# A change to a kernel

A Trainium2 kernel in raw Bass. Each change is traced through the code before it is run; then its result is given, and at the end why.

## The inputs

From the reference program:

~~~python
kernel_name = 'mk_cond_resid_d4_seqx_r8_717b29'
~~~

The reference program's inputs, by name, type and shape:

~~~text
x: float32 [32, 32, 512]
itok_B_0_15: int32 [32]
itok_B_0_2: int32 [32]
itok_B_3_7: int32 [32]
itok_Bx16_0_63: int32 [32, 16]
itok_B_207_1644: int32 [32]
L0_cond_weights: float32 [16, 32, 32]
L1_cond_W: float32 [512, 512]
L1_cond_lora_A: float32 [5, 512, 32]
L1_cond_lora_B_w: float32 [512, 32]
L2_cond_weight: float32 [8, 512, 512]
L3_cond_Wq: float32 [4096, 512]
L3_cond_Wk: float32 [1024, 512]
L3_cond_Wv: float32 [1024, 512]
L3_cond_Wo: float32 [512, 4096]
L3_cond_q_norm_w: float32 [128]
L3_cond_k_norm_w: float32 [128]
L3_cond_k_cache: float32 [64, 32, 8, 128]
L3_cond_v_cache: float32 [64, 32, 8, 128]
~~~

## The kernel

This version passes the check below. Parts that the changes do not touch are left out, as marked.

~~~python
from contextlib import ExitStack
import concourse.bass as bass
import numpy as np
from concourse import mybir
F32 = mybir.dt.float32
F32R = mybir.dt.float32r
I32 = mybir.dt.int32
ALU = mybir.AluOpType
ACT = mybir.ActivationFunctionType
AX_X = mybir.AxisListType.X
P = 128
BANK = 512
B, S, H = 32, 32, 512
TOK = B * S
TT = TOK // P
BT = P // S
KC = H // P
# ... lines 18 to 21 left out
D, HQ, HK = 128, 32, 8
REP = HQ // HK
QW = REP * D
WE = QW + 2 * D
QK = QW + D
PAGES, PS, NPP = 64, 32, 16
L = NPP * PS
KEYS = L + S
NCH = L // P
PPT = P // PS
QS = REP * S
PG = NPP + 1
POOL_PAGES = 6
# ... lines 35 to 37 left out
HALF = D // 2
# ... lines 39 to 44 left out
def f32(ap):
    return ap.bitcast(F32)
class Bench:
    def __init__(self, nc, ctx, prefix):
        self.nc, self.ctx, self.prefix = nc, ctx, prefix
    def sb(self, name, shape, dt=F32):
        return self.ctx.enter_context(self.nc.sbuf_tensor(f"{self.prefix}_{name}", shape, dt))
    def psum(self, name, shape):
        return self.ctx.enter_context(self.nc.psum_tensor(f"{self.prefix}_{name}", shape, F32))
    def sem(self, name):
        return self.ctx.enter_context(self.nc.semaphore(f"{self.prefix}_{name}"))
def three_pass(pe, out, w_hi, w_lo, x_hi, x_lo, first, last):
    pe.matmul(out, w_lo, x_hi, start=first, stop=False)
    pe.matmul(out, w_hi, x_lo, start=False, stop=False)
    return pe.matmul(out, w_hi, x_hi, start=False, stop=last)
def stage_layers(nc, inp, ident, xT_hi, xT_lo, tabs, len_i, x, spare_a, spare_b, wn0, w_in, x3_d):
    with ExitStack() as ctx:
        m = Bench(nc, ctx, "lay")
        room = tabs[:].rearrange("p a t d -> p (a t d)")
# ... lines 64 to 86 left out
        inv = m.sb("inv", [P, HALF])
# ... lines 88 to 94 left out
        ps = [m.psum(f"ps{i}", [P, BANK]) for i in range(8)]
# ... lines 96 to 173 left out
        with nc.Block() as block:
            @block.sync
            def _(sp):
# ... lines 177 to 179 left out
                for i in range(2):
                    half = slice(i * TT // 2, (i + 1) * TT // 2)
# ... lines 182 to 202 left out
            def _(pool):
# ... lines 204 to 218 left out
                lo, hi = slice(0, HALF), slice(HALF, D)
                def table(i, half, values, weights):
# ... lines 221 to 228 left out
            def _(pe):
# ... lines 230 to 232 left out
                for n, u in enumerate(uses):
                    kind, i = u
                    bank = ps[n % 8]
# ... lines 236 to 284 left out
            def _(act):
# ... lines 286 to 292 left out
                for i, u in enumerate(uses):
                    bank, kind, j = ps[i % 8], *u
# ... lines 295 to 324 left out
            def _(dve):
# ... lines 326 to 375 left out
                for i, u in enumerate(uses):
                    bank, kind, j = ps[i % 8], *u
# ... lines 378 to 426 left out
def pages_of(nc, table, b, first, count, engine):
    return nc.values_load_multi_w_load_instructions(table[0:1, bass.ds(b * NPP + first, count)], engines=[engine],
                                                    min_val=0, max_val=PAGES - 1,
                                                    skip_runtime_bounds_check_because=IN_RANGE)[1]
# ... lines 431 to 437 left out
def load_value_page(eng, inp, tile, j, page, sem):
    v_pages = inp["L3_cond_v_cache"].rearrange("g s h d -> g s (h d)")
    r = slice(j % PPT * PS, (j % PPT + 1) * PS)
    eng.dma_start(tile[r, j // PPT, :], v_pages[bass.ds(page, 1)].rearrange("a s c -> (a s) c")).then_inc(sem, 16)
def load_head(eng, inp, c, tile, sem):
    src = inp["wqkv_t"][bass.ds(c, 1)].rearrange("a (k p) e -> p (a k) e", p=P)
    eng.dma_start(tile, src).then_inc(sem, 16)
def stage_project(nc, inp, ident, xT_hi, xT_lo, tabs, wn0, w_in0, table, q0, kT0, vc0, kq_in0, v_in0, q_d, k_d, v_d):
    with ExitStack() as ctx:
        m = Bench(nc, ctx, "prj")
        wn = [wn0, m.sb("wn1", [P, KC, WE])]
# ... lines 449 to 461 left out
        ps = [m.psum(f"ps{i}", [P, 2 * BANK]) for i in range(2)]
        pt = m.psum("pt", [P, 2 * BANK])
        w_in = [w_in0, m.sem("w_in1")]
# ... lines 465 to 473 left out
        normed = m.sem("normed")
        pool_step = m.sem("pool_step")
        turned = m.sem("turned")
# ... lines 477 to 481 left out
        UNROLL = 2 * TT
# ... lines 483 to 491 left out
        with nc.Block() as block:
            @block.sync
            def _(sp):
                sp.sem_inc(stage_free, 2)
                load_head(sp, inp, 1, wn[1][:], w_in[1])
                sp.dma_start(table[:], inp["itok_Bx16_0_63"].rearrange("(a b) j -> a (b j)", a=1)).then_inc(ids_in, 16)
                sp.wait_ge(ids_in, 16)
                def body(it, j, tail):
                    n, c, t, slot = it * UNROLL + j, it * 2 + j // TT, j % TT, j // TT
# ... lines 501 to 507 left out
                    sp.dma_start(q_d[tile, bass.ds(c, 1)].rearrange("b a d x -> d (b a) x"),
                                 qst[j % 2][:, :, 0:QS]).then_inc(stored, 16)
                    sp.dma_start(k_d[tile, :, bass.ds(c * S, S)].rearrange("b d x -> d b x"),
                                 qst[j % 2][:, :, QS:ST]).then_inc(stored, 16)
                    sp.wait_ge(v_staged, n + 1)
                    sp.dma_start(v_d[t, :, bass.ds(c * D, D)], vst[j % 4][:]).then_inc(stored, 16)
# ... lines 514 to 527 left out
            def _(pe):
                def multiply(j):
                    t, slot = j % TT, j // TT % 2
# ... lines 531 to 539 left out
                def body(it, j, tail):
                    n, c, t, slot = it * UNROLL + j, it * 2 + j // TT, j % TT, j // TT
                    if not (tail and j >= UNROLL - 2):
                        pe.wait_ge(roped, n + 1)
                        pe.wait_ge(v_staged, n + 1)
                        if t == TT - 2:
                            pe.wait_ge(w_lo_done, (c + 2) * KC)
                        multiply(j + 2)
                    pe.wait_ge(normed, n + 1)
                    pe.wait_ge(q_staged, n + 2)
                    for h in range(REP + 1):
                        o = pt[:, h * P:(h + 1) * P]
                        last = pe.transpose(o, qn[j % 2][:, h * P:(h + 1) * P], ident[:])
                    last.then_inc(turned, 1)
                loop(pe, body)
            @block.scalar
            def _(act):
                act.sem_inc(q_staged, 2)
                act.wait_ge(w_in[0], 16)
                for k in range(KC):
                    act.activation(wt_hi[0][:, k, :], wn[0][:, k, :], ACT.Copy).then_inc(w_hi_done, 1)
                def squares(j, n):
# ... lines 562 to 564 left out
                    act.activation(sq[j % 2][:, 0:QW], ps[j % 2][:, 0:QW], ACT.Square).then_inc(q_squared, 1)
                    act.wait_ge(k_roped, n + 1)
                    act.activation(sq[j % 2][:, QW:QK], ps[j % 2][:, QW:QK], ACT.Square).then_inc(squared, 1)
                    if not isinstance(n, int) or n >= 4:
                        act.wait_ge(stage_free, n - 1)
                    act.activation(vst[j % 4][:], ps[j % 2][:, QK:WE], ACT.Copy).then_inc(v_staged, 1)
                squares(0, 0)
                squares(1, 1)
                def body(it, j, tail):
                    n, c, t, slot = it * UNROLL + j, it * 2 + j // TT, j % TT, j // TT
                    if split_at(t, tail and slot == 1):
                        if t == 0:
                            act.wait_ge(w_in[1 - slot], (it + 1 + slot) * 16)
                        k = t // 2
                        act.activation(wt_hi[1 - slot][:, k, :], wn[1 - slot][:, k, :], ACT.Copy).then_inc(w_hi_done, 1)
                    if not (tail and j >= UNROLL - 2):
                        squares(j + 2, n + 2)
                    act.wait_ge(turned, n + 1)
# ... lines 583 to 586 left out
                    act.activation(qst[j % 2][:, :, QS:ST], k_src, ACT.Copy).then_inc(q_staged, 1)
                loop(act, body)
            @block.vector
            def _(dve):
                v = nc.vector
                def split_lo(k, slot, done):
                    dve.wait_ge(w_hi_done, done)
                    v.tensor_tensor(wt_lo[slot][:, k, :], wn[slot][:, k, :], f32(wt_hi[slot][:, k, :]),
                                    ALU.subtract).then_inc(w_lo_done, 1)
                for k in range(KC):
                    split_lo(k, 0, k + 1)
                def rope(j, n):
                    t, s = j % TT, j % 2
                    dve.wait_ge(mm_done, n + 1)
                    if not isinstance(n, int) or n >= 2:
                        dve.wait_ge(normed, n - 1)
# ... lines 603 to 605 left out
                    lo, hi = slice(0, HALF), slice(HALF, D)
# ... lines 607 to 609 left out
                    v.tensor_tensor(tb[s][:, QW + HALF:QK], k[:, lo], sn_k[:, t, hi], ALU.mult).then_inc(k_roped, 1)
# ... lines 611 to 613 left out
                    v.tensor_tensor(b[:, :, hi], q[:, :, lo], sn_q[:, t:t + 1, hi].broadcast_to([P, REP, HALF]), ALU.mult).then_inc(roped, 1)
# ... lines 615 to 618 left out
                def body(it, j, tail):
                    n, c, t, slot = it * UNROLL + j, it * 2 + j // TT, j % TT, j // TT
                    if split_at(t, tail and slot == 1):
                        k = t // 2
                        split_lo(k, 1 - slot, (c + 1) * KC + k + 1)
                    if not (tail and j >= UNROLL - 2):
                        rope(j + 2, n + 2)
                loop(dve, body)
            @block.gpsimd
            def _(pool):
                g = nc.gpsimd
                g.memset(power[:], -0.5)
                g.memset(floor[:], D * EPS).then_inc(pool_step, 1)
                pool.wait_ge(pool_step, 1)
                def body(it, j, tail):
                    n, s = it * UNROLL + j, j % 2
                    pool.wait_ge(roped, n + 1)
                    g.tensor_tensor(ta[s][:], ta[s][:], tb[s][:], ALU.add).then_inc(pool_step, 1)
                    pool.wait_ge(reduced, n + 1)
                    pool.wait_ge(q_staged, n + 1)
                    g.tensor_tensor(rs[s][:], ss[s][:], floor[:], ALU.add).then_inc(pool_step, 1)
                    pool.wait_ge(pool_step, n * 3 + 3)
                    g.tensor_tensor(rstd[s][:], rs[s][:], power[:], ALU.pow).then_inc(pool_step, 1)
                    pool.wait_ge(pool_step, n * 3 + 4)
                    r = rstd[s][:].rearrange("p (h a) -> p h a", a=1).broadcast_to([P, REP + 1, D])
                    rows = lambda x: x[s][:].rearrange("p (h d) -> p h d", h=REP + 1)
                    g.tensor_tensor(rows(qn), rows(ta), r, ALU.mult).then_inc(normed, 1)
                loop(pool, body)
SL = 8
# ... lines 648 to 654 stand in the diff
    SPLITS = 4
    EARLY = 7
    with ExitStack() as ctx:
        m = Bench(nc, ctx, "att")
        PA = (PG + 1) // 2
        KA, KB = PA * PS, (PG - PA) * PS
        PAD = 2 * KA
# ... lines 662 to 687 stand in the diff
        k_hi_done = m.sem("k_hi_done")
        q_hi_done = m.sem("q_hi_done")
        k_split = m.sem("k_split")
        q_split = m.sem("q_split")
        v_pool_in = [m.sem(f"v_pool_in{i}") for i in range(2)]
        numbered = m.sem("numbered")
        padded = m.sem("padded")
        masked = m.sem("masked")
        may_reduce = m.sem("may_reduce")
        scored = m.sem("scored")
# ... lines 698 to 717 stand in the diff
                load_value_page(eng, inp, vc[slot], j, pages[j], v_in[slot])
        with nc.Block() as block:
            @block.sync
# ... lines 721 to 728 stand in the diff
                    load_wo(sp, inp, i, wo[i], wo_in[i])
                def body(it, tail):
                    for slot in range(2):
                        b = it * 2 + slot
                        if not tail:
                            pages = pages_of(nc, table, b + 2, 0, NPP, mybir.EngineType.SP)
                            sp.wait_ge(q_split, (b + 1) * HK)
                            sp.wait_ge(k_split, (b + 1) * HK)
                            load_keys(sp, b + 2, slot, pages)
                            sp.wait_ge(valued, (b + 1) * HK)
                            load_values(sp, b + 2, slot, pages)
                        sp.wait_ge(o_staged, (b + 1) * (HK // GROUP) + 2)
                        sp.dma_start(o_d[bass.ds(b, 1)].rearrange("a d x -> (a d) x"),
                                     ost[slot][:].rearrange("p h x -> p (h x)")).then_inc(o_stored[slot], 16)
# ... lines 743 to 748 stand in the diff
            @block.gpsimd
            def _(pool):
                g = nc.gpsimd
                g.iota(key_no[:, 0:L], pattern=[[1, L]], base=0, channel_multiplier=0,
                       allow_small_or_imprecise_dtypes=True).then_inc(numbered, 1)
                g.memset(key_no[:, L:KEYS], -1.0).then_inc(numbered, 1)
                g.memset(key_no[:, KEYS:PAD], MASKED).then_inc(numbered, 1)
                pages0 = pages_of(nc, table, 0, NPP - POOL_PAGES, POOL_PAGES, mybir.EngineType.Pool)
                def load_first(pages):
                    for i in pages:
                        load_value_page(pool, inp, vc[0], NPP - POOL_PAGES + i, pages0[i], v_pool_in[0])
                def split(j, n):
                    pool.wait_ge(k_hi_done, n + 1)
                    g.tensor_tensor(k_lo[j % SPLITS][:], kT[j // HK % 2][:, :, j % HK, :], f32(k_hi[j % SPLITS][:]),
                                    ALU.subtract).then_inc(k_split, 1)
                def body(it, j, first, tail):
                    split(j, it * UNROLL + j)
                    i = (j % HK + 1) % HK
                    b = j // HK + (i < 1)
                    if i < POOL_PAGES and not (first and b < 1) and not (tail and b >= 2):
                        page, = pages_of(nc, table, it * 2 + b, NPP - POOL_PAGES + i, 1, mybir.EngineType.Pool)
                        if not (first and b < 2):
                            pool.wait_ge(valued, (it * 2 + b - 1) * HK)
                        load_value_page(pool, inp, vc[b % 2], NPP - POOL_PAGES + i, page, v_pool_in[b % 2])
                for j in range(UNROLL):
                    body(0, j, True, False)
                    if j in (1, 2):
                        load_first(range((j - 1) * POOL_PAGES // 2, j * POOL_PAGES // 2))
                with pool.Fori(1, B // 2 - 1) as it:
                    for j in range(UNROLL):
                        body(it, j, False, False)
                for j in range(UNROLL):
# ... lines 781 to 841 stand in the diff
                for j in range(UNROLL):
                    body(B // 2 - 1, j, True)
            @block.vector
            def _(dve):
                v = nc.vector
# ... lines 847 to 908 stand in the diff
                with dve.Fori(0, B // 2 - 1) as it:
                    for j in range(UNROLL):
                        body(it, j, False)
                for j in range(UNROLL):
                    body(B // 2 - 1, j, True)
# ... lines 914 to 929 stand in the diff
                    if j % HK == 0:
                        act.wait_ge(kq_in[j // HK % 2], (it + j // UNROLL + 1) * 16 * (PG + 1))
# ... lines 932 to 956 stand in the diff
                                       po[g % 2][:].rearrange("p (h q) -> p h q", h=GROUP), ACT.Copy).then_inc(o_staged, 1)
                with act.Fori(0, B // 2 - 1) as it:
                    for j in range(UNROLL):
# ... lines 960 to 966 stand in the diff
    UNROLL = 2 * Q
    CS = CH // SL
    WG = 2
    with ExitStack() as ctx:
        m = Bench(nc, ctx, "out")
        wt_hi = m.sb("wt_hi", [P, CH, H], F32R)
        wt_lo = m.sb("wt_lo", [P, CH, H], F32R)
# ... lines 974 to 984 stand in the diff
        unit_done = m.sem("unit_done")
        summed = m.sem("summed")
        stored = [m.sem(f"stored{i}") for i in range(2)]
        with nc.Block() as block:
            @block.sync
            def _(sp):
                def load_o(it, i):
# ... lines 992 to 997 stand in the diff
                load_o(0, 0)
                for s in range(2, SL):
                    sp.wait_ge(w_hi, (s - 1) * CS // WG)
                    sp.wait_ge(w_lo, (s - 1) * CS // WG)
                    load_wo(sp, inp, s, wn[s % 2], w_in[s % 2])
                    if s == 3:
                        load_o(0, 1)
                def store(t, s):
                    sp.wait_ge(summed, t + 1)
                    sp.dma_start(out_d[bass.ds(t, 1)].rearrange("a p h -> (a p) h"), y[s]).then_inc(stored[s], 16)
                def body(it, i, first, tail):
                    u = it * UNROLL + i
                    if not (tail and i + 2 >= UNROLL):
                        sp.wait_ge(o_lo_done, u + 1)
                        if (i + 2) % Q == 0 and not (first and i + 2 == Q):
                            sp.wait_ge(summed, it * 2 + (i + 2) // Q - 1)
                        load_o(it, i + 2)
                    if i % Q == 1 and not (first and i == 1):
                        store(it * 2 + i // Q - 1, (i // Q + 1) % 2)
# ... lines 1017 to 1027 left out
            def _(pe):
                def body(it, i, tail):
                    u, q = it * UNROLL + i, i % Q
                    pe.wait_ge(o_lo_done, u + 1)
                    if isinstance(it, int) and i < Q:
                        pe.wait_ge(w_lo, (q + 1) * CQ // WG)
                    if q == 0 and not (isinstance(it, int) and it == 0):
                        pe.wait_ge(summed, it * 2 + i // Q - 1)
                    for c in range(CQ):
                        w = q * CQ + c
                        last = three_pass(pe, py[i // Q][:], o_hi[i % 2][:, c, :], o_lo[i % 2][:, c, :], wt_hi[:, w, :],
                                          wt_lo[:, w, :], w == 0, w == CH - 1)
                    last.then_inc(unit_done, 1)
                for i in range(UNROLL):
                    body(0, i, False)
                with pe.Fori(1, TT // 2) as it:
                    for i in range(UNROLL):
                        body(it, i, False)
            @block.scalar
            def _(act):
                def split_w(q):
                    for c in range(q * CQ, (q + 1) * CQ, WG):
                        s = c // CS
                        act.wait_ge(w_in[s % 2], 16 * (s // 2 + 1))
# ... lines 1052 to 1058 stand in the diff
                    dst = o_hi[i % 2][:].rearrange("p c (b t) -> p c b t", b=BT)
                    act.activation(dst, src, ACT.Copy).then_inc(o_hi_done, 1)
                for i in range(UNROLL):
                    if i < Q:
# ... lines 1063 to 1068 stand in the diff
            def _(dve):
                v = nc.vector
                def split_w(q):
                    for c in range(q * CQ, (q + 1) * CQ, WG):
                        s = c // CS
                        dve.wait_ge(w_hi, c // WG + 1)
                        v.tensor_tensor(wt_lo[:, c:c + WG, :], wn[s % 2][:, c % CS:c % CS + WG, :],
                                        f32(wt_hi[:, c:c + WG, :]), ALU.subtract).then_inc(w_lo, 1)
# ... lines 1077 to 1082 left out
                def body(it, i, peeled):
                    u = it * UNROLL + i
                    dve.wait_ge(o_hi_done, u + 1)
                    src = o_n[i % 2][:].rearrange("p b (c t) -> p c b t", c=CQ)
                    dst = o_lo[i % 2][:].rearrange("p c (b t) -> p c b t", b=BT)
                    hi = f32(o_hi[i % 2][:]).rearrange("p c (b t) -> p c b t", b=BT)
                    v.tensor_tensor(dst, src, hi, ALU.subtract).then_inc(o_lo_done, 1)
                    if i == 1 and not peeled:
                        add(it * 2 - 1, 1, it - 1, isinstance(it, int))
                    if i == Q + 1:
                        add(it * 2, 0, it, peeled)
# ... lines 1094 to 1099 left out
                with dve.Fori(2, TT // 2) as it:
                    for i in range(UNROLL):
                        body(it, i, False)
                add(TT - 1, 1, TT // 2 - 1, False)
def program(nc, inp, out):
    x3_d = nc.dram_tensor("x3_scratch", [TT, P, H], F32).ap()
    q_d = nc.dram_tensor("q_scratch", [B, HK, D, QS], F32).ap()
# ... lines 1107 to 1112 stand in the diff
        room_a = m.sb("room_a", [P, PG * HK * PS])
        room_b = m.sb("room_b", [P, NCH * HK * D])
        x = room_a[:, 0:TT * H].rearrange("p (t h) -> p t h", t=TT)
        wn0 = room_b[:, 0:KC * WE].rearrange("p (k e) -> p k e", k=KC)
        kT0 = room_a[:].rearrange("p (j h t) -> p j h t", j=PG, h=HK)
        vc0 = room_b[:].rearrange("p (c x) -> p c x", c=NCH)
        q0 = m.sb("q0", [P, HK, QS])
        kq_in0, v_in0 = m.sem("kq_in0"), m.sem("v_in0")
        table = m.sb("table", [1, B * NPP], I32)
        len_i = m.sb("len_i", [P, B], I32)
        with ExitStack() as early:
            e = Bench(nc, early, "early")
            xT_hi = e.sb("xT_hi", [P, KC, TOK], F32R)
            xT_lo = e.sb("xT_lo", [P, KC, TOK], F32R)
            tabs = e.sb("tabs", [P, 4, TT, D])
            w_in = e.sem("w_in")
            stage_layers(nc, inp, ident, xT_hi, xT_lo, tabs, len_i, x, q0[:].rearrange("p h q -> p (h q)"), room_b[:, KC * WE:], wn0, w_in, x3_d)
            stage_project(nc, inp, ident, xT_hi, xT_lo, tabs, wn0, w_in, table, q0, kT0, vc0, kq_in0, v_in0, q_d, k_d, v_d)
# ... lines 1131 to 1138 stand in the diff
def inverse_frequencies():
    return (np.float32(1.0) / np.power(np.float32(THETA), np.arange(0, D, 2, dtype=np.float32) / np.float32(D))).astype(np.float32)
def laid_out(inputs):
    a = {n: np.asarray(inputs[n]) for n in INPUTS}
    heads = lambda n: a[n].reshape(HK, -1, H)
# ... lines 1144 to 1166 left out
~~~

## The check

Each version is built for the chip and then run in the instruction-level simulator with its race detector on. The run must end, and the outputs must be finite and agree with the reference within bounds. A version can fail by a data race, a semaphore race, a deadlock, NaN or inf, wrong values, a read of memory that it has not written, or a refusal by the build. The simulator fills memory that was never written with NaN and refuses most reads of bytes that still belong to an earlier tile.

## Change 1, to the kernel above

~~~diff
--- before.py
+++ after.py
@@ -648,7 +648,7 @@
 def load_wo(eng, inp, s, tile, sem):
     w = HQ * D // SL
     eng.dma_start(tile[:], inp["wo_t"][s * w:(s + 1) * w].rearrange("(c p) o -> p c o", p=P)).then_inc(sem, 16)
-def stage_attend(nc, inp, ident, table, len_i, wo, wo_in, q0, kT0, vc0, kq_in0, v_in0, q_d, k_d, v_d, o_d):
+def stage_attend(nc, inp, ident, table, len_i, wo, wo_in, q0, kT0, vc0, kq_in0, v_in0, q_d, k_d, v_d, o_d, inv_d):
     GROUP = 4
     UNROLL = 2 * HK
     AHEAD = 4
@@ -662,26 +662,27 @@
         kT = [kT0, m.sb("kT1", [P, PG, HK, PS])]
         k_hi = [m.sb(f"k_hi{i}", [P, PG, PS], F32R) for i in range(SPLITS)]
         k_lo = [m.sb(f"k_lo{i}", [P, PG, PS], F32R) for i in range(SPLITS)]
-        q_hi = [m.sb(f"q_hi{i}", [P, QS], F32R) for i in range(SPLITS)]
-        q_lo = [m.sb(f"q_lo{i}", [P, QS], F32R) for i in range(SPLITS)]
+        q_hi = [m.sb(f"q_hi{i}", [P, GROUP, QS], F32R) for i in range(2)]
+        q_lo = [m.sb(f"q_lo{i}", [P, GROUP, QS], F32R) for i in range(2)]
         vc = [vc0, m.sb("vc1", [P, NCH, HK * D])]
         q = [q0, m.sb("q1", [P, HK, QS])]
-        vn = [m.sb(f"vn{i}", [S, HK * D]) for i in range(2)]
+        vz = [m.sb(f"vz{i}", [P, HK // GROUP, GROUP, D]) for i in range(2)]
         lens = m.sb("lens", [P, B])
         key_no = m.sb("key_no", [P, PAD])
         mask = [m.sb(f"mask{i}", [P, PAD]) for i in range(2)]
         neg = [m.sb(f"neg{i}", [P, PAD]) for i in range(2)]
         nmax = [m.sb(f"nmax{i}", [P, 1]) for i in range(2)]
-        prob = [m.sb(f"prob{i}", [P, KEYS]) for i in range(2)]
-        total = [m.sb(f"total{i}", [P, 1]) for i in range(2)]
-        inv = [m.sb(f"inv{i}", [P, 1]) for i in range(2)]
-        pT = [m.sb(f"pT{i}", [P, NCH + 1, P]) for i in range(2)]
+        prob = [m.sb(f"prob{i}", [P, GROUP, KEYS]) for i in range(2)]
+        pn = [m.sb(f"pn{i}", [P, GROUP, S]) for i in range(2)]
+        total = [m.sb(f"total{i}", [P, HK]) for i in range(2)]
+        inv = m.sb("inv", [P, B * HK])
+        invT = m.sb("invT", [P, 2, P])
+        pT = [m.sb(f"pT{i}", [P, NCH, P]) for i in range(2)]
+        pnT = [m.sb(f"pnT{i}", [P, P]) for i in range(2)]
         ost = [m.sb(f"ost{i}", [P, HK, P]) for i in range(2)]
         ps = [m.psum(f"ps{i}", [P, 2, BANK]) for i in range(2)]
-        pa = m.psum("pa", [P, BANK])
-        pb = m.psum("pb", [P, BANK])
+        pt = [m.psum(f"pt{i}", [P, BANK]) for i in range(2)]
         po = [m.psum(f"po{i}", [P, BANK]) for i in range(2)]
-        NA = 2
         lens_ready = m.sem("lens_ready")
         kq_in = [kq_in0, m.sem("kq_in1")]
         v_in = [v_in0, m.sem("v_in1")]
@@ -698,20 +699,31 @@
         maxed = m.sem("maxed")
         exped = m.sem("exped")
         inverted = m.sem("inverted")
-        normed = m.sem("normed")
-        turned_a = m.sem("turned_a")
-        turned_b = m.sem("turned_b")
-        out_a = m.sem("out_a")
-        out_b = m.sem("out_b")
+        turned = m.sem("turned")
+        new_turned = m.sem("new_turned")
+        inv_turned = m.sem("inv_turned")
+        kept = m.sem("kept")
+        new_kept = m.sem("new_kept")
+        inv_kept = m.sem("inv_kept")
+        inv_stored = m.sem("inv_stored")
+        zeroed = m.sem("zeroed")
+        gathered = m.sem("gathered")
         valued = m.sem("valued")
         o_staged = m.sem("o_staged")
         o_stored = [m.sem(f"o_stored{i}") for i in range(2)]
+        INV_AT = (GROUP - 1, UNROLL - 1)
+        def bank_of(j):
+            return (j // GROUP * (GROUP + 1) + j % GROUP) % 2
+        def new_bank_of(j):
+            return (j // GROUP * (GROUP + 1) + GROUP) % 2
         def load_keys(eng, b, slot, pages):
             load_new_keys(eng, q_d, k_d, b, q[slot], kT[slot], kq_in[slot])
             for j, page in enumerate(pages):
                 load_key_page(eng, inp, kT[slot], j, page, kq_in[slot])
         def load_new_values(eng, b, slot):
-            eng.dma_start(vn[slot][:], v_d[bass.ds(b, 1)].rearrange("a s c -> (a s) c")).then_inc(v_in[slot], 16)
+            for i in range(GROUP):
+                src = v_d[bass.ds(b, 1)].rearrange("a s (g h d) -> (a s) g h d", g=HK // GROUP, h=GROUP)
+                eng.dma_start(vz[slot][i * S:(i + 1) * S, :, i, :], src[:, :, i, :]).then_inc(v_in[slot], 16)
         def load_values(eng, b, slot, pages):
             load_new_values(eng, b, slot)
             for j in range(NPP - POOL_PAGES):
@@ -721,8 +733,9 @@
             def _(sp):
                 for slot in range(2):
                     sp.sem_inc(o_stored[slot], 16)
+                pages = pages_of(nc, table, 1, 0, NPP, mybir.EngineType.SP)
+                sp.wait_ge(zeroed, 2)
                 load_new_values(sp, 0, 0)
-                pages = pages_of(nc, table, 1, 0, NPP, mybir.EngineType.SP)
                 load_keys(sp, 1, 1, pages)
                 load_values(sp, 1, 1, pages)
                 for i in range(2):
@@ -743,6 +756,10 @@
                 with sp.Fori(0, B // 2 - 1) as it:
                     body(it, False)
                 body(B // 2 - 1, True)
+                for half in range(2):
+                    sp.wait_ge(inv_kept, half + 1)
+                    sp.dma_start(inv_d[half * P:(half + 1) * P, :], invT[:, half, :]).then_inc(inv_stored, 16)
+                sp.wait_ge(inv_stored, 32)
                 for slot in range(2):
                     sp.wait_ge(o_stored[slot], (B // 2 + 1) * 16)
                     sp.wait_ge(wo_in[slot], 16)
@@ -781,61 +798,78 @@
                     body(B // 2 - 1, j, False, True)
             @block.tensor
             def _(pe):
-                def scores(j, n):
+                def scores(j, n, group):
                     i, x = j % 2, j % SPLITS
-                    pe.wait_ge(q_split, n + 1)
+                    qh, ql = (a[j // GROUP % 2][:, j % GROUP, :] for a in (q_hi, q_lo))
+                    if j % GROUP == 0:
+                        pe.wait_ge(q_split, (group + 1) * GROUP)
                     pe.wait_ge(k_split, n + 1)
-                    three_pass(pe, ps[i][:, 0, 0:KA], q_hi[x][:], q_lo[x][:], k_hi[x][:, 0:PA, :], k_lo[x][:, 0:PA, :], True, True)
-                    three_pass(pe, ps[i][:, 1, 0:KB], q_hi[x][:], q_lo[x][:], k_hi[x][:, PA:PG, :], k_lo[x][:, PA:PG, :],
+                    three_pass(pe, ps[i][:, 0, 0:KA], qh, ql, k_hi[x][:, 0:PA, :], k_lo[x][:, 0:PA, :], True, True)
+                    three_pass(pe, ps[i][:, 1, 0:KB], qh, ql, k_hi[x][:, PA:PG, :], k_lo[x][:, PA:PG, :],
                                True, True).then_inc(scored, 1)
-                def turn(j):
-                    p = prob[j % 2]
-                    for c in range(NA, NCH):
-                        pe.transpose(pb[:, (c - NA) * P:(c - NA + 1) * P], p[:, c * P:(c + 1) * P], ident[:])
-                    pe.transpose(pb[0:S, (NCH - NA) * P:(NCH - NA + 1) * P], p[:, L:KEYS], ident[:]).then_inc(turned_b, 1)
-                    for c in range(NA):
-                        t = pe.transpose(pa[:, c * P:(c + 1) * P], p[:, c * P:(c + 1) * P], ident[:])
-                    t.then_inc(turned_a, 1)
+                def turn(j, bank):
+                    p = prob[j // GROUP % 2][:, j % GROUP, :]
+                    for c in range(NCH):
+                        t = pe.transpose(bank[:, c * P:(c + 1) * P], p[:, c * P:(c + 1) * P], ident[:])
+                    t.then_inc(turned, 1)
+                def turn_new(j, group, bank):
+                    pe.wait_ge(gathered, group + 1)
+                    pe.transpose(bank[:, 0:P], pn[j // GROUP % 2][:].rearrange("p h t -> p (h t)"), ident[:]).then_inc(new_turned, 1)
+                def turn_inv(half, bank):
+                    pe.wait_ge(inverted, (half + 1) * B // 2)
+                    pe.transpose(bank[:, P:2 * P], inv[:, half * P:(half + 1) * P], ident[:]).then_inc(inv_turned, 1)
                 def values(j, n):
                     s, h = j // HK % 2, j % HK
                     cols = slice(h * D, (h + 1) * D)
                     o = po[j // GROUP % 2][:, j % GROUP * P:(j % GROUP + 1) * P]
-                    pe.wait_ge(out_b, n + 1)
-                    for c in range(NA, NCH):
-                        pe.matmul(o, vc[s][:, c, cols], pT[j % 2][:, c, :], start=(c == NA), stop=False)
-                    pe.matmul(o, vn[s][:, cols], pT[j % 2][0:S, NCH, :], start=False, stop=False)
-                    pe.wait_ge(out_a, n + 1)
-                    for c in range(NA):
-                        t = pe.matmul(o, vc[s][:, c, cols], pT[j % 2][:, c, :], start=False, stop=(c == NA - 1))
-                    t.then_inc(valued, 1)
+                    pe.wait_ge(kept, n + 1)
+                    for c in range(NCH):
+                        pe.matmul(o, vc[s][:, c, cols], pT[j % 2][:, c, :], start=(c == 0 and j % GROUP == 0), stop=False)
+                def new_values(j, group):
+                    s, g = j // HK % 2, j // GROUP % 2
+                    pe.wait_ge(new_kept, group + 1)
+                    for h in range(GROUP):
+                        t = pe.matmul(po[g][:, h * P:(h + 1) * P], vz[s][:, g, h, :], pnT[g][:], start=False, stop=(h == GROUP - 1))
+                    t.then_inc(valued, GROUP)
                 pe.wait_ge(padded, 2)
-                scores(0, 0)
-                scores(1, 1)
+                scores(0, 0, 0)
+                scores(1, 1, 0)
                 for i in range(2):
                     pe.wait_ge(maxed, i + 1)
-                    scores(i + 2, i + 2)
-                    pe.wait_ge(normed, i + 1)
-                    if i:
-                        pe.wait_ge(out_a, i)
-                        pe.wait_ge(out_b, i)
-                    turn(i)
+                    scores(i + 2, i + 2, 0)
+                    pe.wait_ge(exped, i + 1)
+                    turn(i, pt[bank_of(i)])
                 def body(it, j, tail):
                     n = it * UNROLL + j
                     b = it * 2 + j // HK
+                    group = it * (UNROLL // GROUP) + j // GROUP
+                    late = tail and j + 2 >= UNROLL
                     if j % GROUP == 0:
-                        pe.wait_ge(o_staged, it * (UNROLL // GROUP) + j // GROUP + 1)
+                        pe.wait_ge(o_staged, group + 1)
                     if j % HK == 0:
-                        pe.wait_ge(v_in[j // HK], (it + 1) * (PG - POOL_PAGES) * 16)
+                        pe.wait_ge(v_in[j // HK], (it + 1) * (NPP - POOL_PAGES + GROUP) * 16)
                         pe.wait_ge(v_pool_in[j // HK], (it + 1) * POOL_PAGES * 16)
                     values(j, n)
                     if not (tail and j + AHEAD >= UNROLL):
                         pe.wait_ge(maxed, n + 3)
-                        scores(j + AHEAD, n + AHEAD)
-                    if not (tail and j + 2 >= UNROLL):
-                        pe.wait_ge(normed, n + 3)
-                        pe.wait_ge(out_a, n + 2)
-                        pe.wait_ge(out_b, n + 2)
-                        turn(j + 2)
+                        scores(j + AHEAD, n + AHEAD, group + 1)
+                    if j % GROUP == GROUP - 2:
+                        pe.wait_ge(kept, n + 1)
+                        turn_new(j, group, pt[new_bank_of(j)])
+                        if tail and j + 1 in INV_AT:
+                            turn_inv(INV_AT.index(j + 1), pt[new_bank_of(j)])
+                    if j % GROUP == GROUP - 1:
+                        new_values(j, group)
+                    if not late:
+                        x = j + 2
+                        pe.wait_ge(exped, n + 3)
+                        if x % GROUP == 0:
+                            pe.wait_ge(kept, n + 2)
+                        elif x % GROUP == 1:
+                            pe.wait_ge(new_kept, group + 1)
+                        else:
+                            pe.wait_ge(kept, n + 1)
+                        turn(x, pt[bank_of(x)])
                 with pe.Fori(0, B // 2 - 1) as it:
                     for j in range(UNROLL):
                         body(it, j, False)
@@ -847,62 +881,75 @@
                 for i in range(2):
                     v.memset(ps[i][:, 1, KB:KA], 0.0).then_inc(padded, 1)
                 v.tensor_copy(lens[:], len_i[:]).then_inc(lens_ready, 1)
+                for slot in range(2):
+                    v.memset(vz[slot][:], 0.0).then_inc(zeroed, 1)
                 def smallest(j):
                     halves = [a.rearrange("p (a k) -> p a k", a=2) for a in (neg[j % 2][:], mask[j // HK % 2][:])]
                     v.tensor_tensor_reduce(halves[0], halves[1], ps[j % 2][:, :, 0:KA], 1.0, 3.0e38,
                                            ALU.add, ALU.min, nmax[j % 2][:]).then_inc(maxed, 1)
                 def make_mask(b, slot):
                     v.tensor_scalar(mask[slot][:], key_no[:], lens[:, bass.ds(b, 1)], MASKED, ALU.is_ge, ALU.mult).then_inc(masked, 1)
-                def split_q(j, n, it):
-                    if not isinstance(n, int) or n >= SPLITS:
-                        dve.wait_ge(scored, n - SPLITS + 1)
-                    if j % HK == 0:
-                        dve.wait_ge(kq_in[j // HK % 2], (it + j // UNROLL + 1) * 16 * (PG + 1))
-                    src = q[j // HK % 2][:, j % HK, :]
-                    v.tensor_copy(q_hi[j % SPLITS][:], src).then_inc(q_hi_done, 1)
-                    dve.wait_ge(q_hi_done, n + 1)
-                    v.tensor_tensor(q_lo[j % SPLITS][:], src, f32(q_hi[j % SPLITS][:]), ALU.subtract).then_inc(q_split, 1)
+                def q_part(g, it):
+                    s, h = g * GROUP // HK % 2, g * GROUP % HK
+                    return q[s][:, h:h + GROUP, :], q_hi[g % 2], q_lo[g % 2]
+                def split_q_hi(g, it, group):
+                    if not isinstance(group, int) or group >= 2:
+                        dve.wait_ge(scored, (group - 1) * GROUP)
+                    if g * GROUP % HK == 0:
+                        dve.wait_ge(kq_in[g * GROUP // HK % 2], (it + g * GROUP // UNROLL + 1) * 16 * (PG + 1))
+                    src, hi, lo = q_part(g, it)
+                    v.tensor_copy(hi[:], src).then_inc(q_hi_done, 1)
+                def split_q_lo(g, it, group):
+                    dve.wait_ge(q_hi_done, group + 1)
+                    src, hi, lo = q_part(g, it)
+                    v.tensor_tensor(lo[:], src, f32(hi[:]), ALU.subtract).then_inc(q_split, GROUP)
                 def minimum(j, n, b):
                     dve.wait_ge(scored, n + 1)
+                    if not isinstance(n, int) or n >= 2:
+                        dve.wait_ge(exped, n - 1)
                     if j % HK == 0:
                         dve.wait_ge(masked, b + 1)
                     dve.sem_inc(may_reduce, 1)
                     smallest(j)
-                def normalize(j, n):
+                def gather(j, n):
                     dve.wait_ge(exped, n + 1)
-                    v.reciprocal(inv[j % 2][:], total[j % 2][:]).then_inc(inverted, 1)
-                    dve.wait_ge(inverted, n + 1)
-                    v.tensor_scalar(prob[j % 2][:], prob[j % 2][:], inv[j % 2][:, 0:1], None, ALU.mult).then_inc(normed, 1)
+                    v.tensor_copy(pn[j // GROUP % 2][:], prob[j // GROUP % 2][:, :, L:KEYS]).then_inc(gathered, 1)
+                def invert(j, n, b):
+                    s = j // HK % 2
+                    dve.wait_ge(exped, n + 1)
+                    v.reciprocal(inv[:, bass.ds(b * HK, HK)], total[s][:]).then_inc(inverted, 1)
                 def keep(j, n):
-                    dve.wait_ge(turned_a, n + 1)
-                    v.tensor_copy(pT[j % 2][:, 0:NA, :], pa[:, 0:NA * P].rearrange("p (c q) -> p c q", c=NA)).then_inc(out_a, 1)
-                split_q(0, 0, 0)
-                split_q(1, 1, 0)
+                    dve.wait_ge(turned, n + 1)
+                    v.tensor_copy(pT[j % 2][:], pt[bank_of(j)][:].rearrange("p (c q) -> p c q", c=NCH)).then_inc(kept, 1)
+                split_q_hi(0, 0, 0)
+                split_q_lo(0, 0, 0)
                 dve.wait_ge(padded, 2)
                 dve.wait_ge(numbered, 3)
                 dve.wait_ge(lens_ready, 1)
                 make_mask(0, 0)
                 minimum(0, 0, 0)
-                split_q(2, 2, 0)
-                split_q(3, 3, 0)
+                split_q_hi(1, 0, 1)
+                split_q_lo(1, 0, 1)
                 minimum(1, 1, 0)
                 make_mask(1, 1)
-                normalize(0, 0)
                 keep(0, 0)
                 minimum(2, 2, 0)
-                normalize(1, 1)
-                for i in range(SPLITS, EARLY):
-                    split_q(i, i, 0)
                 def body(it, j, tail):
-                    n = it * UNROLL + j
+                    n, g = it * UNROLL + j, j // GROUP + 2
+                    group = it * (UNROLL // GROUP) + g
                     if not (tail and j + 3 >= UNROLL):
                         minimum(j + 3, n + 3, it * 2 + (j + 3) // HK)
                     if not (tail and j + 1 >= UNROLL):
                         keep(j + 1, n + 1)
-                    if not (tail and j + 2 >= UNROLL):
-                        normalize(j + 2, n + 2)
-                    if not (tail and j + EARLY >= UNROLL):
-                        split_q(j + EARLY, n + EARLY, it)
+                    if not (tail and g >= UNROLL // GROUP):
+                        if j % GROUP == 0:
+                            split_q_hi(g, it, group)
+                        if j % GROUP == 2:
+                            split_q_lo(g, it, group)
+                    if j % GROUP == 1:
+                        gather(j + 2, n + 2)
+                    if j % HK == HK - 3:
+                        invert(j + 2, n + 2, it * 2 + j // HK)
                     if not tail and j % HK == HK - 4:
                         dve.wait_ge(maxed, n + 4)
                         make_mask(it * 2 + 2 + j // HK, j // HK)
@@ -914,16 +961,21 @@
             @block.scalar
             def _(act):
                 act.sem_inc(o_staged, 2)
-                def exps(j, n):
-                    if not isinstance(n, int) or n >= 2:
-                        act.wait_ge(turned_a, n - 1)
+                def exps(j, n, b, group):
+                    s, h = j // HK % 2, j % HK
+                    if j % GROUP == 0 and (not isinstance(group, int) or group >= 2):
+                        act.wait_ge(new_turned, group - 1)
+                    if h == 0 and (not isinstance(b, int) or b >= 2):
+                        act.wait_ge(inverted, b - 1)
                     act.wait_ge(maxed, n + 1)
-                    act.activation(prob[j % 2][:], neg[j % 2][:, 0:KEYS], ACT.Exp, bias=nmax[j % 2][:, 0:1], scale=-1.0,
-                                   accum_out=total[j % 2][:]).then_inc(exped, 1)
-                def keep(j, n):
-                    act.wait_ge(turned_b, n + 1)
-                    act.activation(pT[j % 2][:, NA:NCH, :], pb[:, 0:(NCH - NA) * P].rearrange("p (c q) -> p c q", q=P), ACT.Copy)
-                    act.activation(pT[j % 2][0:S, NCH, :], pb[0:S, (NCH - NA) * P:(NCH - NA + 1) * P], ACT.Copy).then_inc(out_b, 1)
+                    act.activation(prob[j // GROUP % 2][:, j % GROUP, :], neg[j % 2][:, 0:KEYS], ACT.Exp, bias=nmax[j % 2][:, 0:1], scale=-1.0,
+                                   accum_out=total[s][:, h:h + 1]).then_inc(exped, 1)
+                def keep_new(j, group):
+                    act.wait_ge(new_turned, group + 1)
+                    act.activation(pnT[j // GROUP % 2][:], pt[new_bank_of(j)][:, 0:P], ACT.Copy).then_inc(new_kept, 1)
+                def keep_inv(half, j):
+                    act.wait_ge(inv_turned, half + 1)
+                    act.activation(invT[:, half, :], pt[new_bank_of(j)][:, P:2 * P], ACT.Copy).then_inc(inv_kept, 1)
                 def split_k(j, n, it):
                     if not isinstance(n, int) or n >= SPLITS:
                         act.wait_ge(scored, n - SPLITS + 1)
@@ -932,25 +984,27 @@
                     act.activation(k_hi[j % SPLITS][:], kT[j // HK % 2][:, :, j % HK, :], ACT.Copy).then_inc(k_hi_done, 1)
                 split_k(0, 0, 0)
                 split_k(1, 1, 0)
-                exps(0, 0)
+                exps(0, 0, 0, 0)
                 split_k(2, 2, 0)
                 split_k(3, 3, 0)
-                exps(1, 1)
-                keep(0, 0)
-                exps(2, 2)
+                exps(1, 1, 0, 0)
+                exps(2, 2, 0, 0)
                 for i in range(SPLITS, EARLY):
                     split_k(i, i, 0)
                 def body(it, j, tail):
                     n = it * UNROLL + j
-                    if not (tail and j + 1 >= UNROLL):
-                        keep(j + 1, n + 1)
+                    group = it * (UNROLL // GROUP) + j // GROUP
+                    if j % GROUP == GROUP - 1:
+                        keep_new(j, group)
+                        if tail and j in INV_AT:
+                            keep_inv(INV_AT.index(j), j)
                     if not (tail and j + 3 >= UNROLL):
-                        exps(j + 3, n + 3)
+                        exps(j + 3, n + 3, it * 2 + (j + 3) // HK, group + (j % GROUP + 3) // GROUP)
                     if not (tail and j + EARLY >= UNROLL):
                         split_k(j + EARLY, n + EARLY, it)
                     if j % GROUP == GROUP - 1:
                         g = j // GROUP
-                        act.wait_ge(valued, n + 1)
+                        act.wait_ge(valued, (group + 1) * GROUP)
                         if g % 2 == 0:
                             act.wait_ge(o_stored[j // HK], (it + 1) * 16)
                         act.activation(ost[j // HK][:, g % 2 * GROUP:(g % 2 + 1) * GROUP, :],
@@ -960,7 +1014,7 @@
                         body(it, j, False)
                 for j in range(UNROLL):
                     body(B // 2 - 1, j, True)
-def stage_output(nc, inp, ident, wn, w_in, room, o_d, x3_d, out_d):
+def stage_output(nc, inp, ident, wn, w_in, room, room_b, o_d, inv_d, x3_d, out_d):
     CH = HQ * D // P
     Q = 4
     CQ = CH // Q
@@ -974,11 +1028,14 @@
         o_n = [m.sb(f"o_n{i}", [P, BT, CQ * S]) for i in range(2)]
         o_hi = [m.sb(f"o_hi{i}", [P, CQ, P], F32R) for i in range(2)]
         o_lo = [m.sb(f"o_lo{i}", [P, CQ, P], F32R) for i in range(2)]
+        inv = [room_b[:, i * BT * CQ * S:(i + 1) * BT * CQ * S].rearrange("p (b x) -> p b x", b=BT) for i in range(2)]
         x3, y = ([room[:, (2 * a + i) * H:(2 * a + i + 1) * H] for i in range(2)] for a in range(2))
         py = [m.psum(f"py{i}", [P, BANK]) for i in range(2)]
         w_hi = m.sem("w_hi")
         w_lo = m.sem("w_lo")
         o_in = [m.sem(f"o_in{i}") for i in range(2)]
+        inv_in = [m.sem(f"inv_in{i}") for i in range(2)]
+        o_scaled = m.sem("o_scaled")
         x3_in = [m.sem(f"x3_in{i}") for i in range(2)]
         o_hi_done = m.sem("o_hi_done")
         o_lo_done = m.sem("o_lo_done")
@@ -992,6 +1049,8 @@
                     t, q, s = it * 2 + i // Q, i % Q, i % 2
                     src = o_d[bass.ds(t * BT, BT), :, q * CQ * S:(q + 1) * CQ * S].rearrange("b d x -> d b x")
                     sp.dma_start(o_n[s][:], src).then_inc(o_in[s], 16)
+                    scale = inv_d[bass.ds(t * BT, BT), q * CQ * S:(q + 1) * CQ * S]
+                    sp.dma_start(inv[s], scale.partition_broadcast(P)).then_inc(inv_in[s], 16)
                     if q == 0:
                         x = x3_d[bass.ds(t, 1)].rearrange("a p h -> (a p) h")
                         sp.dma_start(x3[i // Q % 2], x).then_inc(x3_in[i // Q % 2], 16)
@@ -1052,7 +1111,7 @@
                         act.activation(wt_hi[:, c:c + WG, :], wn[s % 2][:, c % CS:c % CS + WG, :], ACT.Copy).then_inc(w_hi, 1)
                 def body(it, i):
                     u = it * UNROLL + i
-                    act.wait_ge(o_in[i % 2], (it * (UNROLL // 2) + i // 2 + 1) * 16)
+                    act.wait_ge(o_scaled, u + 1)
                     if not isinstance(u, int) or u >= 2:
                         act.wait_ge(unit_done, u - 1)
                     src = o_n[i % 2][:].rearrange("p b (c t) -> p c b t", c=CQ)
@@ -1063,6 +1122,17 @@
                         split_w(i)
                     body(0, i)
                 with act.Fori(1, TT // 2) as it:
+                    for i in range(UNROLL):
+                        body(it, i)
+            @block.gpsimd
+            def _(pool):
+                g = nc.gpsimd
+                def body(it, i):
+                    u, s = it * UNROLL + i, i % 2
+                    pool.wait_ge(o_in[s], (it * (UNROLL // 2) + i // 2 + 1) * 16)
+                    pool.wait_ge(inv_in[s], (it * (UNROLL // 2) + i // 2 + 1) * 16)
+                    g.tensor_tensor(o_n[s][:], o_n[s][:], inv[s], ALU.mult).then_inc(o_scaled, 1)
+                with pool.Fori(0, TT // 2) as it:
                     for i in range(UNROLL):
                         body(it, i)
             @block.vector
@@ -1107,6 +1177,7 @@
     k_d = nc.dram_tensor("k_scratch", [B, D, HK * S], F32).ap()
     v_d = nc.dram_tensor("v_scratch", [TT, P, HK * D], F32).ap()
     o_d = nc.dram_tensor("o_scratch", [B, D, HK * P], F32).ap()
+    inv_d = nc.dram_tensor("inv_scratch", [B * HK, P], F32).ap()
     with ExitStack() as ctx:
         m = Bench(nc, ctx, "all")
         ident = m.sb("ident", [P, P])
@@ -1131,8 +1202,8 @@
         wo = [m.sb(f"wo{i}", [P, HQ // SL, H]) for i in range(2)]
         wo_in = [m.sem(f"wo_in{i}") for i in range(2)]
         v_rows = v_d.rearrange("t (b s) c -> (t b) s c", s=S)
-        stage_attend(nc, inp, ident, table, len_i, wo, wo_in, q0, kT0, vc0, kq_in0, v_in0, q_d, k_d, v_rows, o_d)
-        stage_output(nc, inp, ident, wo, wo_in, room_a, o_d, x3_d, out.rearrange("(t b) s h -> t (b s) h", b=BT))
+        stage_attend(nc, inp, ident, table, len_i, wo, wo_in, q0, kT0, vc0, kq_in0, v_in0, q_d, k_d, v_rows, o_d, inv_d)
+        stage_output(nc, inp, ident, wo, wo_in, room_a, room_b, o_d, inv_d.rearrange("(b h) q -> b (h q)", b=B), x3_d, out.rearrange("(t b) s h -> t (b s) h", b=BT))
 INPUTS = ["x", "itok_B_0_15", "itok_B_0_2", "itok_B_3_7", "itok_Bx16_0_63", "itok_B_207_1644", "L0_cond_weights",
           "L1_cond_W", "L1_cond_lora_A", "L1_cond_lora_B_w", "L2_cond_weight", "L3_cond_Wq", "L3_cond_Wk", "L3_cond_Wv",
           "L3_cond_Wo", "L3_cond_q_norm_w", "L3_cond_k_norm_w", "L3_cond_k_cache", "L3_cond_v_cache"]
~~~

### Trace

1. The diff in order.
- `stage_attend` gains `inv_d`.
- Buffers: q_hi/q_lo hold groups of 4 heads. vn becomes a zero-padded vz. prob is [P,4,544] x2. pn, pnT and invT are new, total is [P,8] x2, and inv holds 256 columns. PSUM pa/pb become pt[0..1].
- Semaphores: turned, new_turned, inv_turned, kept, new_kept, inv_kept, inv_stored, zeroed and gathered come in. normed, turned_a/b and out_a/b go.
- SP: four new-value DMAs per batch, a `zeroed` wait, and a store of invT at the end.
- PE: scores by q group, turn/turn_new/turn_inv, values and new_values.
- DVE: memset vz, q split by group, gather, invert, keep.
- ACT: exps into the group's prob, keep_new, keep_inv.
- Output stage: inv in room_b, loads on inv_in, a Pool multiply giving o_scaled, and ACT waits on it.

2. Space. Per-partition bytes outside the stage: room_a 17408, room_b 16384, q0 4096, table 2048, len_i 128, ident 512, wo 16384, in all 56960. Inside:
- kT1 17408, k_hi/k_lo 17408, q_hi/q_lo 8192, vc1 16384, q1 4096, vz 8192.
- lens 128, key_no 2304, mask 4608, neg 4608, nmax 8, prob 17408.
- pn 1024, total 64, inv 1024, invT 1024, pT 4096, pnT 1024, ost 8192.

These give 117192, so about 174 KB against roughly 208 KiB. PSUM is ps 4 + pt 2 + po 2 = 8 banks. Both fit.

3. vz. Does every row read have a writer? `v.memset(vz[slot][:], 0.0)` covers 128 rows and SP waits `zeroed, 2` before loading. Each DMA has shape [32,2,128] on both sides. The count is 10 + 4 = 14 DMAs, matching `(NPP - POOL_PAGES + GROUP) * 16`; the old one was 11 = 10 + 1. Reuse waits `valued, (b + 1) * HK`, and `valued` rises by 4 after the group's last matmul. In new_values the contraction index is (head, token), and only block h of vz is nonzero, so the sum is right.

4. po accumulation. Head 0 of the group starts with start=True, which clears the 2 KiB bank's bits. Heads 1 to 3 find clear bits in their own columns and overwrite, and later chunks and new_values add. Per the Trainium skill's PSUM page this is the first-matmul-only idiom with disjoint columns. The next clear in that bank is two groups later, after `o_staged, group + 1` (initial 2), meaning group-2 is staged. Correct.

5. The q split. Group 2 at DVE body 0 waits scored 4, given by scores(3) in the prelude. PE scores(8) at body 4 needs q_split 12, given at DVE body 2. Group 4 at body 8 waits kq_in[0] at (it+2)*288. SP issues those keys after q_split 8 and k_split 8, both reached before then. No cycle.

6. prob, pn, pnT, total.
- exps(4G) waits new_turned G-1, so turn_new(G-2) is over. PE issued it after all four turns of that group, and it waited `gathered`, which also protects pn.
- pnT's last reader, new_values(G-2), precedes turn_new(G) on PE, and keep_new waits for the latter.
- total reuse waits `inverted, b - 1`. The neg reuse waits `exped, n - 1`.
- pT: keep(n) waits turn(n), which PE issues after values(n-2).

All ordered.

7. Progress around bodies 1 to 3. DVE body 1 gathers head 3 once exped is 4 (ACT body 0). PE body 2 needs kept 3 (DVE body 1) and gathered 1, then turn(4) needs exped 5 (ACT body 1) and kept 4 (DVE body 2, fed by turn(3) in PE body 1). PE body 3 needs new_kept 1 from ACT body 3's first instruction, which needs only new_turned. ACT's staging wait on valued 4 follows. At the tail, turn_inv(1) in PE body 14 needs inverted 32, from DVE body 13, which needs exps(15) in ACT body 12. No deadlock appears.

8. pt banks. `bank_of` gives heads 0..3 banks 0,1,0,1, new part 0, heads 4..7 banks 1,0,1,0, new part 1. Twenty uses per trip, so parity repeats. The ordinary waits are:
- turn(2): kept 1, for bank 0.
- turn(3): kept 2, for bank 1.
- turn_new in body 2: kept 3, for bank 0.
- turn(4): kept 4, for bank 1.
- turn(5): `new_kept, group + 1`, for bank 0.
- turn(6): kept 5, for bank 1.

Each covers the previous reader of its bank when that bank holds only the new part.

9. The tail adds a second reader: does turn(5) wait for it? With it = 15, INV_AT = (3, 15), PE body 2 writes `bank[:, P:2 * P]` in pt[0] through turn_inv(0). Its own wait, inverted >= 16, is long met. ACT body 3 then runs:
- `keep_new(j, group)`, reading pt[0][:, 0:128] and incrementing new_kept to 61;
- `keep_inv(INV_AT.index(j), j)`, which waits inv_turned 1 and reads pt[0][:, 128:256].

PE body 3 has n = 243 and group = 60. Its waits are kept 244, maxed 246, new_kept 61, exped 246 and again new_kept 61. Since j + 2 = 5 is not late, it runs `turn(x, pt[bank_of(x)])` with bank_of(5) = (5 + 1) % 2 = 0. That writes all 512 columns of pt[0], including 128:256.

10. Does some other wait cover keep_inv? exped 246 means exps(5) of this trip, issued in ACT body 2, before keep_inv. exps(6), the first one after keep_inv, is exped 247, which turn(5) does not require. maxed 246 and kept 244 come from DVE work whose exped waits are earlier still. inv_kept is waited only by SP, after its main body. new_kept belongs to the ACT instruction in front of keep_inv, and its completion does not say that the later read has completed. Nothing orders PE's write with ACT's read. The same bytes are touched, and also the same bank and quadrants, which the skill's PSUM page treats as a collision. The intervening four new_values matmuls supply time only, not an order.

11. The second half: turn_inv(1) is in body 14, and after it no turn is issued (j + 2 >= 16), so pt[1] stays intact. Only half 0 is exposed.

12. Output stage. room_b use is 2048 of 4096 floats. inv_stored 32 is awaited before the block ends. Row b*8+h of inv_d matches column order (h q) of o_d. Pool multiplies SBUF operands in place after o_in and inv_in, and ACT waits o_scaled u+1. Reload waits o_lo_done, downstream of the multiply. Sound.

13. Weighing. The data paths, counts and space hold. The one open edge is the ACT read of pt[0][:, 128:256] in keep_inv(0) against PE's turn(5) in the last trip, missing on every schedule. The forecast is that the race detector reports a data race there. A pass would need it to overlook the pair.

Verdict before the run: it fails with a data race (chance of passing: 6 in 100).

### Result

The version failed with a data race.

~~~text
PsumBankConflict: PSUM bank conflict (core 0): Activation READ(att_pt0) and the earlier PE WRITE(att_pt0) both use PSUM bank 4, partitions 0-31, and nothing orders them: the earlier instruction is PE instruction #6028 and engine Activation is only synchronized with PE instructions through #6027.
Prior Instruction I-7101 :  PE Matmult wait:S[att_inverted]>=16 out=[dt.float32@att_pt0_set+128:[[512, 128], [1, 128]]] in=[dt.float32@all_ident_set:[[128, 128], [1, 128]], dt.float32@att_inv_set:[[256, 128], [1, 128]]] start_tensor_calc=True stop_tensor_calc=True is_transpose=True tile_size=(128, 128) tile_position=(0, 0)  update:S[att_inv_turned]++1
Current Instruction I-7924 : ACT Activation wait:S[att_new_turned]>=61 out=[dt.float32@att_pnT0_set:[[128, 128], [1, 128]]] in=[dt.float32@att_pt0_set:[[512, 128], [1, 128]], 0, 1, 0] func=ActivationFunctionType.Copy  update:S[att_new_kept]++1
~~~

## Trying a fix

Step 10 names a different pair. Here I-7101 is PE's `turn_inv(0)`, instruction #6028, writing columns 128 to 255 of att_pt0. I-7924 is ACT's `keep_new`, reading columns 0 to 127 of that bank after new_turned 61. In the last trip, PE body 2 issues `turn_new`, which raises new_turned to 61, and then `turn_inv`; that wait therefore reaches only #6027. The added `turn_inv` call set the fault off. ACT can wait for inv_turned before either read, and PE's `turn(5)` has to wait for both reads, which is the edge step 10 found missing. Calling `keep_inv` first supplies both: inv_turned covers both transposes in PE order, and new_kept comes after both reads in ACT order. Swapping the PE calls would leave `turn(5)` open. The same line serves body 15.

~~~diff
--- before.py
+++ after.py
@@ -996,7 +996,7 @@
                     group = it * (UNROLL // GROUP) + j // GROUP
                     if j % GROUP == GROUP - 1:
-                        keep_new(j, group)
                         if tail and j in INV_AT:
                             keep_inv(INV_AT.index(j), j)
+                        keep_new(j, group)
                     if not (tail and j + 3 >= UNROLL):
                         exps(j + 3, n + 3, it * 2 + (j + 3) // HK, group + (j % GROUP + 3) // GROUP)
~~~

ACT now starts both reads after inv_turned, and the existing new_kept waits hold `turn(5)` behind both. inv_turned needs inverted 16 or 32. The second comes from DVE body 13, fed by `exps(15)` in ACT body 12, so no cycle arises in ACT body 15. Counts and space stay as they were. The remaining risk is in the output stage, which the failed run had not reached; its waits and layouts trace cleanly. Chance of passing: 88 in 100.

The patched version passed the check.

The pass confirms that, with `keep_inv` first, the detector finds both reads of each pt bank ordered against PE's writes in both halves; the patched version was not run on a chip. It does not show whether turn(5) would have been reported by itself. This cures the fault. In the last trip `keep_new` now waits for `turn_inv`, and PE's `new_values`, which waits for new_kept, also waits for `keep_inv`. Explicit waits for inv_turned before `keep_new` and for inv_kept before turn(5) would also serve.

## Why change 1 failed

The Trainium skill's PSUM page decides: two engines' accesses to one bank and quadrant need an order, whatever the columns. Before the change, turned_b came from the last transpose into pb and out_b from ACT's last read of it. By that page, an overlap in time on a chip raises PSUM_COLLISION and colliding reads mostly return wrong data; whether these would overlap is not shown.

The trace in hindsight. The outcome was forecast rightly but through another pair: steps 9 and 10 blame PE turn(5) against ACT keep_inv(0). Step 9 set down both accesses to pt[0] and the new_kept 61 wait, but never compared keep_new with the turn_inv write. Its list of PE body 3's waits also leaves out k_split 248 in `scores(7)`; that split is Pool's, fed by `split_k(7)` in ACT body 0, before keep_inv, so it does not close the edge.

Step 11, "Only half 0 is exposed", is false: turn_inv(1) in body 14 writes pt[1] while keep_new in body 15 waits only for new_turned 64, so both halves are exposed. Step 13, "The one open edge", is false: the reported pair is another.

The missing turn(5) edge also follows from the code, as new_kept came from the instruction before keep_inv; the message does not test it. In the patched version that edge is present, since keep_new now follows keep_inv on ACT.

To carry over. When a second PE transpose is added to a PSUM bank behind one that already signals a reader, check that every read of that bank by another engine in the same quadrants is ordered against each write there, even in other columns: either the read waits for the write, or the write waits for the read. Check too that what frees the bank for the next write shows that every read of it has ended.
